# Moving the three-way bf16 split of the softmax row maxima from VectorE to GpSimd, and re-spacing the maxima/shift order and the embed steps

A Trainium2 kernel in raw Bass, reviewed for correctness before it was run.

## The reference

~~~python
import numpy as np
import jax
import jax.numpy as jnp
def _softmax(x, axis=-1):
    return jax.nn.softmax(x, axis=axis)
def _gelu(x):
    return jax.nn.gelu(x, approximate=True)
def _silu(x):
    return jax.nn.silu(x)
def _sigmoid(x):
    return jax.nn.sigmoid(x)
def _layernorm(x, axis=-1, eps=1e-05):
    m = jnp.mean(x, axis=axis, keepdims=True)
    v = jnp.var(x, axis=axis, keepdims=True)
    return (x - m) / jnp.sqrt(v + eps)
def _scatter_add(tgt, idx, src, axis=0):
    return tgt.at[idx].add(src)
def _segment_sum(src, seg, n):
    return jax.ops.segment_sum(src, seg, n)
kernel_name = 'mk_early_fusion_d1_tok_img256_r4_fdeaf4'
def setup_inputs(seed: int=0):
    np.random.seed(seed)
    _w = jnp.asarray
    def _rec_inputs():
        import jax
        import jax.numpy as jnp
        _rk = jax.random.key(seed)
        x = -7.10856e-05 + 0.999911 * jax.random.normal(jax.random.fold_in(_rk, 1), (8, 64, 128, 64), jnp.float32)
        txt = -0.000161634 + 0.479995 * jax.random.normal(jax.random.fold_in(_rk, 2), (8, 32, 64), jnp.float32)
        return (x, txt)
    x, txt = _rec_inputs()
    def _L0_tok_setup():
        import jax, jax.numpy as jnp
        import numpy as np
        PATCH_LEN = 16
        STRIDE = 8
        PAD = 8
        key = jax.random.key(seed)
        k1, k2 = jax.random.split(key)
        x = jax.random.normal(k1, (32, 64, 128, 64), dtype=jnp.float32)
        in_feat = 64 * (PATCH_LEN // 2 + 1) * 2
        W = jax.random.normal(k2, (64, in_feat), dtype=jnp.float32) * 0.02
        return {'x': x, 'W': W}
    _L0_tok_all = _L0_tok_setup()
    _L0_tok_in = {k: v for k, v in _L0_tok_all.items() if k in ('W',)}
    del _L0_tok_all
    def _L0_attn_setup():
        import jax, jax.numpy as jnp
        import numpy as np
        DIM = 64
        NUM_HEADS = 4
        HEAD_DIM = DIM // NUM_HEADS
        SCALE = HEAD_DIM ** (-0.5)
        key = jax.random.key(seed)
        k1, k2, k3, k4 = jax.random.split(key, 4)
        B, N, C = (2, 1024, DIM)
        x = jax.random.normal(k1, (B, N, C), dtype=jnp.float32)
        w_qkv = jax.random.normal(k2, (3 * C, C), dtype=jnp.float32) * C ** (-0.5)
        w_proj = jax.random.normal(k3, (C, C), dtype=jnp.float32) * C ** (-0.5)
        b_proj = jax.random.normal(k4, (C,), dtype=jnp.float32) * 0.02
        return {'x': x, 'w_qkv': w_qkv, 'w_proj': w_proj, 'b_proj': b_proj}
    _L0_attn_all = _L0_attn_setup()
    _L0_attn_in = {k: v for k, v in _L0_attn_all.items() if k in ('w_qkv', 'w_proj', 'b_proj')}
    del _L0_attn_all
    def _L0_ffn_setup():
        import jax, jax.numpy as jnp
        import numpy as np
        B, T, D, H, E = (16, 1024, 64, 128, 8)
        key = jax.random.key(seed)
        ks = jax.random.split(key, 5)
        x = jax.random.normal(ks[0], (B, T, D), dtype=jnp.float32)
        gate_w = jax.random.normal(ks[1], (D, E), dtype=jnp.float32) * 0.02
        gate_b = jnp.zeros((E,), dtype=jnp.float32)
        W1 = jax.random.normal(ks[2], (E, D, H), dtype=jnp.float32) * 0.02
        b1 = jnp.zeros((E, H), dtype=jnp.float32)
        W2 = jax.random.normal(ks[3], (E, H, D), dtype=jnp.float32) * 0.02
        b2 = jnp.zeros((E, D), dtype=jnp.float32)
        return {'x': x, 'gate_w': gate_w, 'gate_b': gate_b, 'W1': W1, 'b1': b1, 'W2': W2, 'b2': b2}
    _L0_ffn_all = _L0_ffn_setup()
    _L0_ffn_in = {k: v for k, v in _L0_ffn_all.items() if k in ('gate_w', 'gate_b', 'W1', 'b1', 'W2', 'b2')}
    del _L0_ffn_all
    return {'x': x, 'txt': txt, 'L0_tok_W': _L0_tok_in['W'], 'L0_attn_w_qkv': _L0_attn_in['w_qkv'], 'L0_attn_w_proj': _L0_attn_in['w_proj'], 'L0_attn_b_proj': _L0_attn_in['b_proj'], 'L0_ffn_gate_w': _L0_ffn_in['gate_w'], 'L0_ffn_gate_b': _L0_ffn_in['gate_b'], 'L0_ffn_W1': _L0_ffn_in['W1'], 'L0_ffn_b1': _L0_ffn_in['b1'], 'L0_ffn_W2': _L0_ffn_in['W2'], 'L0_ffn_b2': _L0_ffn_in['b2']}
def reference(x, txt, L0_tok_W, L0_attn_w_qkv, L0_attn_w_proj, L0_attn_b_proj, L0_ffn_gate_w, L0_ffn_gate_b, L0_ffn_W1, L0_ffn_b1, L0_ffn_W2, L0_ffn_b2):
    import jax
    import jax.numpy as jnp
    def _L0_tok_ref(x, W):
        import jax, jax.numpy as jnp
        import numpy as np
        PATCH_LEN = 16
        STRIDE = 8
        PAD = 8
        B, C, T, V = x.shape
        xp = jnp.pad(x, ((0, 0), (0, 0), (0, PAD), (0, 0)), mode='edge')
        Tp = T + PAD
        N = (Tp - PATCH_LEN) // STRIDE + 1
        idx = jnp.arange(N)[:, None] * STRIDE + jnp.arange(PATCH_LEN)[None, :]
        patches = xp[:, :, idx, :]
        patches = jnp.transpose(patches, (0, 4, 2, 3, 1))
        xf = jnp.fft.rfft(patches, axis=-2, norm='ortho')
        F = xf.shape[-2]
        x_real = xf.real.reshape(B, V, N, F * C)
        x_imag = xf.imag.reshape(B, V, N, F * C)
        x_emb = jnp.concatenate([x_real, x_imag], axis=-1)
        x_emb = x_emb @ W.T
        return x_emb.reshape(B, V * N, -1)
    def _L0_attn_ref(x, w_qkv, w_proj, b_proj):
        import jax, jax.numpy as jnp
        import numpy as np
        DIM = 64
        NUM_HEADS = 4
        HEAD_DIM = DIM // NUM_HEADS
        SCALE = HEAD_DIM ** (-0.5)
        B, N, C = x.shape
        H, D = (NUM_HEADS, HEAD_DIM)
        qkv = x @ w_qkv.T
        qkv = qkv.reshape(B, N, 3, H, D).transpose(2, 0, 3, 1, 4)
        q, k, v = (qkv[0], qkv[1], qkv[2])
        attn = jnp.einsum('bhnd,bhmd->bhnm', q, k) * SCALE
        attn = jax.nn.softmax(attn, axis=-1)
        out = jnp.einsum('bhnm,bhmd->bhnd', attn, v)
        out = out.transpose(0, 2, 1, 3).reshape(B, N, C)
        out = out @ w_proj.T + b_proj
        return out
    def _L0_ffn_ref(x, gate_w, gate_b, W1, b1, W2, b2):
        import jax, jax.numpy as jnp
        import numpy as np
        B, T, D, H, E = (16, 1024, 64, 128, 8)
        Bb, Tt, Dd = x.shape
        Ee = gate_w.shape[1]
        xf = x.reshape(-1, Dd)
        N = xf.shape[0]
        logits = xf @ gate_w + gate_b
        probs = jax.nn.softmax(logits, axis=-1)
        top2_vals, top2_idx = jax.lax.top_k(probs, 2)
        cw = jnp.zeros((N, Ee), dtype=xf.dtype).at[jnp.arange(N)[:, None], top2_idx].add(top2_vals)
        def step(acc, params):
            w1, bb1, w2, bb2, we = params
            h = jax.nn.gelu(xf @ w1 + bb1, approximate=False)
            y = h @ w2 + bb2
            return (acc + we[:, None] * y, None)
        out, _ = jax.lax.scan(step, jnp.zeros_like(xf), (W1, b1, W2, b2, cw.T))
        return out.reshape(Bb, Tt, Dd)
    h = _L0_tok_ref(x, L0_tok_W)
    h = jnp.concatenate([h, txt], axis=1)
    h = h + _L0_attn_ref(_layernorm(h, axis=-1), L0_attn_w_qkv, L0_attn_w_proj, L0_attn_b_proj)
    h = h + _L0_ffn_ref(_layernorm(h, axis=-1), L0_ffn_gate_w, L0_ffn_gate_b, L0_ffn_W1, L0_ffn_b1, L0_ffn_W2, L0_ffn_b2)
    return h
_drawn_inputs = setup_inputs
def setup_inputs(seed=0):
    import zlib
    import numpy as np
    out = dict(_drawn_inputs(seed))
    spreads = {'L0_ffn_gate_b': (0.0, 0.1), 'L0_ffn_b1': (0.0, 0.8), 'L0_ffn_b2': (0.0, 0.1)}
    factors = {'L0_ffn_W1': 7.059, 'L0_ffn_W2': 6.027}
    for name, (base, spread) in spreads.items():
        noise = np.random.default_rng([zlib.crc32(name.encode()), seed]).standard_normal(out[name].shape)
        drawn = base * np.exp(spread * noise) if base else spread * noise
        out[name] = jnp.asarray(drawn.astype(out[name].dtype))
    for name, factor in factors.items():
        out[name] = (out[name] * factor).astype(out[name].dtype)
    return out
~~~

## The kernel before

This version passed the check below.

Parts that the change does not touch are left out, as marked.

~~~python
from contextlib import ExitStack
import concourse.bass as bass
from concourse import mybir
F32 = mybir.dt.float32
BF16 = mybir.dt.bfloat16
I32 = mybir.dt.int32
ALU = mybir.AluOpType
ACT = mybir.ActivationFunctionType
AX = mybir.AxisListType
P = 128
B, C, T, V = 8, 64, 128, 64
TXT = 32
D = 64
PATCH, STRIDE = 16, 8
NPATCH = T // STRIDE
NFREQ = PATCH // 2 + 1
IMG = V * NPATCH
L = IMG + TXT
H, DH = 4, 16
E, HID = 8, 128
PAIRS = B // 2
CH = L // 3
NCH = 3
QTP = IMG // P + 1
LP = QTP * P
KT = IMG // P
HALF = IMG // 2
SCALE = float(DH) ** -0.5
EPS = 1e-5
ROWS = 6 * DH
QC = [slice(0, 3 * P), slice(3 * P, 6 * P), slice(6 * P, L)]
QW = [q.stop - q.start for q in QC]
WQ = max(QW)
UPC = 1 + KT * H
UNITS = NCH * UPC
GROUPS = NCH * KT
TPC = 3
QR = H * TPC
Q_TILES = [TPC, TPC, TPC - 1]
MAX_OF = [2 * H * n + 1 for n in Q_TILES]
MAX_OF[-1] += NCH
MAXU = sum(MAX_OF) + NCH
PARTS = [(0, 0), (0, 1), (1, 0), (0, 2), (1, 1), (2, 0)]
C_ID, C_CENTRE, C_MEAN, C_FOLD, C_ORDER, C_TAIL, C_DFT = 0, 128, 256, 384, 448, 456, 488
TOK_ROWS = 2 * NFREQ
TOK_DIMS = P // TOK_ROWS
TOK_TILES = -(-D // TOK_DIMS)
C_COLS = C_DFT + 2 * 8 * TOK_DIMS
AT_VALUES = [0, 3]
AT_RECIP = 8
AT_NORMALISE = [24, 26, 28]
AT_FINISH = [27, 30, 33]
AT_SPREAD = [0, 2, 2]
AT_STACK = [1, 3]
AT_EMBED = [list(range(34, 49, 2)), list(range(50, 65, 2))]
AT_VARY = [74, 75, 76]
AT_ROOT = [77, 78, 79, 80]
AT_TOKENISE = [AT_EMBED[0][-1], AT_EMBED[1][-1], 66, 68, 70, 72, AT_VARY[-1], 86, 88, 90]
AT_PROJECT = {"odd": [36, 39, 42], "even": [92, 94, 97]}
AT_FIRST = {"project": [0, 2, 4], "values": [8, 11]}
X_CUTS = 4
X_DMAS = 4 * (X_CUTS + 1) + 1
X_EARLY = 14
AT_LOAD = {"first": [2 + 3 * k for k in range(X_DMAS - X_EARLY)], "load": [30 + 3 * k for k in range(X_DMAS)]}
AT_FFN = 60
def max_order():
    order = [(0, 0, 0), (0, 0, 1), (-1, NCH - 1, None)] + [(0, 0, i) for i in range(2, MAX_OF[0])]
    for c in range(1, NCH):
        order += [(0, c, 0), (0, c, 1), (0, c - 1, None)] + [(0, c, i) for i in range(2, MAX_OF[c])]
    return order
MAX_ORDER = max_order()
SHIFT_INDEX = {c: n + (MAXU if d < 0 else 0) for n, (d, c, i) in enumerate(MAX_ORDER) if i is None}
STARTS = [UPC * QW[0] * c for c in range(NCH)] + [UPC * L]
MAX_START = -41 * WQ
def unit_at(time):
    slot, time = divmod(time, STARTS[-1])
    c = max(c for c in range(NCH) if STARTS[c] <= time)
    return UNITS * slot + UPC * c + (time - STARTS[c]) // QW[c]
MAX_PLACE = [unit_at(MAX_START + STARTS[-1] * n // MAXU) for n in range(MAXU)]
LAST_SHIFT = MAX_PLACE[-1] + 1
def hosted(u, this, following):
    found = []
    for d in (0, 1):
        if not (this, following)[d]:
            continue
        for n, (back, c, i) in enumerate(MAX_ORDER):
            if MAX_PLACE[n] + UNITS * d == u and d + back >= 0:
                found.append((d + back, c, i, n - MAXU * back))
    if this and not following and u == LAST_SHIFT:
        found.append((0, NCH - 1, None, SHIFT_INDEX[NCH - 1]))
    return found
PV_LAG = 2 * H
N_SETUP = 13
SHIFT_DMAS = TPC
N_FFN = 8
PRESETS = 23
USES = {"tokenise": 10, "project": 3, "values": 2, "finish": 3}
def build(nc, x, txt, tok_w, w_qkv, w_proj, b_proj, gate_w, gate_b, w1, b1, w2, b2, consts, out):
    with ExitStack() as ctx:
        def sb(name, shape, dt=F32):
            return ctx.enter_context(nc.sbuf_tensor(name, shape, dt))
        def sem(name):
            return ctx.enter_context(nc.semaphore(name))
        recip_rows = nc.dram_tensor("recip_rows", [H, L], F32, kind="Internal").ap()
        cw_dram = nc.dram_tensor("gates_by_expert", [E, B * L], F32, kind="Internal").ap()
# ... lines 106 to 136 left out
        TILES = 2 * KT + 2
# ... lines 138 to 147 left out
        psum = ctx.enter_context(nc.psum_tensor("bank", [P, 8, 512], F32))
# ... lines 149 to 153 left out
        setup_loaded = sem("setup_loaded")
        ffn_loaded = sem("ffn_loaded")
        preset = sem("preset")
        setup_psum = sem("setup_psum")
        setup_done = sem("setup_done")
        x_loaded = sem("x_loaded")
        x_half = [sem("x_half0"), sem("x_half1")]
        side_full = sem("side_full")
        side_free = sem("side_free")
        roots_step = sem("roots_step")
        roots2_step = sem("roots2_step")
        h_copied = sem("h_copied")
        h_stored = sem("h_stored")
        part1_done = sem("part1_done")
        part2_done = sem("part2_done")
        part3_done = sem("part3_done")
        stacked = sem("stacked")
        v_ready = sem("v_ready")
        max_scores = sem("max_scores")
        max_done = sem("max_done")
        neg_max = sem("neg_max")
        neg_step = sem("neg_step")
        shifted = sem("shifted")
        scores_ready = sem("scores_ready")
        exp_done = sem("exp_done")
        pv_done = sem("pv_done")
        o_ready = sem("o_ready")
        o_free = sem("o_free")
        den_moved = sem("den_moved")
        recip_done = sem("recip_done")
        recip_moved = sem("recip_moved")
        recip_spread = sem("recip_spread")
        on_ready = sem("on_ready")
        norm_full = sem("norm_full")
        norm_read = sem("norm_read")
        gate_step = sem("gate_step")
        gate_exp = sem("gate_exp")
        cw_stored = sem("cw_stored")
        cw_loaded = [[sem(f"cw_loaded{i}_{c}") for c in range(NCH)] for i in range(2)]
        hid_full = sem("hid_full")
        gelu_done = sem("gelu_done")
        y_full = sem("y_full")
        y_read = sem("y_read")
# ... lines 197 to 206 left out
        def sb1(name, shape, dt=F32):
            return phase1.enter_context(nc.sbuf_tensor(name, shape, dt))
        def sbe(name, shape, dt=F32):
            return early.enter_context(nc.sbuf_tensor(name, shape, dt, side="right"))
        qk_part = [sbe(f"part{i}", [P, L], BF16) for i in range(3)]
        xt = [sbe(f"x{i}", [P, NPATCH + 1, 4, V]) for i in range(2)]
        text_in = sbe("text_in", [TXT, 2, D])
        h_new = sbe("h_new", [P, L])
        qk_rest = sbe("qk_rest", [P, L])
        qs = [sb_(f"q_stack{i}", [P, H, LP], BF16) for i, sb_ in enumerate((sbe, sb1))]
        ks = [sb_(f"k_stack{i}", [P, H, LP], BF16) for i, sb_ in enumerate((sbe, sb1))]
        v_tiles = [sb1(f"v_tiles{i}", [P, KT, H, 32]) for i in range(2)]
        v_tail = [sb1(f"v_tail{i}", [P, P]) for i in range(2)]
        max_parts = sb1("max_parts", [P, NCH, QR, 3])
        max_tail = sb1("max_tail", [P, NCH])
        negm = sb1("negm", [P, 3, TPC, H])
        neg_rest = sb1("neg_rest", [P, 3, TPC, H])
        neg_part = sb1("neg_part", [P, 3, TPC, 3, H], BF16)
        m_part = sb1("m_part", [3 * QR, P], BF16)
        probs = sb1("probs", [P, 3, H, WQ])
# ... lines 227 to 230 left out
        N_HID, N_PROD, FOLDS, STORES, LAG = 4, 2, 3, 5, 2
        cwb = [ctx.enter_context(nc.sbuf_tensor(f"cwb{i}", [P, E, L], F32, side="right")) for i in range(2)]
# ... lines 233 to 236 left out
        out_tail = [sb(f"out_tail{i}", [TXT, 2, D]) for i in range(2)]
        g_values0 = USES["tokenise"] + USES["project"]
        g_slot0 = g_values0 + USES["values"]
        g_slot1 = g_slot0 + USES["values"] + 2 * USES["project"] + USES["tokenise"]
        per_slot = USES["values"] + USES["finish"] + USES["project"]
        per_round = 2 * per_slot + USES["tokenise"]
        g_epilogue = g_slot1 + 2 * per_round + 2 * per_slot - USES["project"] + USES["finish"]
        def slot_plan(odd, q):
            return (2 * q + 1, g_slot1 + per_round * q) if odd else (2 * q + 2, g_slot1 + per_slot + per_round * q)
        def side_steps(u, stages, b, par, q, g):
            ahead = q + 1 if par else q + 2
            order = []
            for i in range(3):
                if "finish" in stages and u == AT_SPREAD[i]:
                    order.append(("spread", i, b - 1, 1 - par, q, g))
            for i in range(2):
                if "following" in stages and u == AT_STACK[i] + (AT_FIRST["project"][-1] if "first" in stages else 0):
                    order.append(("stack", i, b + 1, 1 - par, q + 1, g))
            if u == AT_RECIP and "finish" in stages:
                order.append(("recip", 0, b - 1, 1 - par, q, g))
            if "load" in stages and u in AT_LOAD["load"]:
                order.append(("load", AT_LOAD["load"].index(u), None, None, q + 2, g))
            if "first" in stages and u in AT_LOAD["first"]:
                order.append(("load", X_EARLY + AT_LOAD["first"].index(u), None, None, 1, g))
            if "first" in stages and u == AT_FFN:
                order.append(("ffn", 0, None, None, None, g))
            for name, stage, at, t, tpar, pair in (
                    ("first", "project", AT_FIRST["project"], b + 1, 1 - par, q + 1),
                    ("first", "values", AT_FIRST["values"], b + 1, 1 - par, q + 1),
                    ("values", "values", AT_VALUES, b + 1, 1 - par, q + 1),
                    ("finish", "finish", AT_FINISH, b - 1, 1 - par, q),
                    ("tokenise", "tokenise", AT_TOKENISE, None, None, q + 2),
                    ("project", "project", AT_PROJECT["odd" if par else "even"], b + 2, par, ahead)):
                if name in stages:
                    if stage == "finish" and u in AT_NORMALISE:
                        order.append(("normalise", AT_NORMALISE.index(u), t, tpar, pair, g))
                    if stage == "tokenise" and u in AT_VARY[:-1]:
                        order.append(("vary", AT_VARY.index(u), None, None, pair, g))
                    if u in at:
                        order.append((stage, at.index(u), t, tpar, pair, g))
                    if stage == "tokenise":
                        for i in range(2):
                            if u in AT_EMBED[i][:-1]:
                                order.append(("embed", (i, AT_EMBED[i].index(u)), None, None, pair, g))
                        if u in AT_ROOT:
                            order.append(("root", 1 + AT_ROOT.index(u), None, None, pair, g))
                    g = g + USES[stage]
            return order
        def max_steps(u, stages, b, par):
            return [("maxima" if i is not None else "shift", (c, i, n), b + d, par ^ d, None, None)
                    for d, c, i, n in hosted(u, True, "following" in stages)]
        NORM = [("centre", 0), ("centre", 1), ("centre", 2), ("roots", 0), ("newton", 0), ("newton", 1), ("newton", 2),
                ("parts", 0), ("scale", 0), ("scale", 1), ("scale", 2), ("gates", 0)] \
            + [("choose", i) for i in range(6)] + [("turn", 0)]
        FIRST_NORM = dict(zip([50, 51, 52, 54, 55, 56, 57, 58, 60, 62, 64, 66, 68, 70, 72, 74, 76, 78, 81],
                              [[step] for step in NORM]))
        NEXT = ("following", "values")
        BESIDE = {0: ("following", "first", "tokenise", "project"), "odd": NEXT + ("load", "project", "finish"),
                  "even": NEXT + ("project", "finish", "tokenise"), 5: NEXT + ("project", "finish"),
                  6: NEXT + ("finish",), 7: ("finish",)}
        def run_phase1(eng, attend_unit, side, after_slot, norm_step=None, weigh_unit=None):
            def slot(b, par, q, g, stages):
                for u in range(UNITS):
                    attend_unit(b, par, u, g)
                    for step in max_steps(u, stages, b, par):
                        side(*step)
                    if weigh_unit:
                        weigh_unit(b, par, u, g)
                    for step in side_steps(u, stages, b, par, q, g):
                        side(*step)
                    if isinstance(b, int) and b == B - 1 and norm_step:
                        for name, i in FIRST_NORM.get(u, []):
                            norm_step(eng, name, i, 0)
                after_slot(b, par)
            for i in range(USES["tokenise"]):
                for j in range(7 if i < 2 else 0):
                    side("embed", (i, j), None, None, 0, 0)
                for j in range(2 if i == 6 else 0):
                    side("vary", j, None, None, 0, 0)
                side("tokenise", i, None, None, 0, 0)
                for j in range(4 if i == 6 else 0):
                    side("root", 1 + j, None, None, 0, 0)
            for i in range(USES["project"]):
                side("project", i, 0, 0, 0, USES["tokenise"])
            for i in range(2):
                side("stack", i, 0, 0, 0, 0)
            for i in range(USES["values"]):
                side("values", i, 0, 0, 0, g_values0)
            for u in range(MAX_PLACE[0], 0):
                for _, c, i, n in hosted(u, True, False):
                    side("maxima" if i is not None else "shift", (c, i, n), 0, 0, None, None)
            slot(0, 0, -1, g_slot0, BESIDE[0])
            for q in range(2):
# ... lines 330 to 355 left out
        def max_slot(t, c, i, n):
            if isinstance(t, int) and t == B - 1 and (c, i) == (NCH - 1, None):
                return MAXU * B - 1, 0, MAXU * B - 1
            t, n = (t + 1, n - MAXU) if n >= MAXU else (t, n)
            at = MAXU * t + n - 1
            if isinstance(t, int) and t == 0:
                at = n if n < 2 else n - 1
                return at, n % 3, at - 1 if n in (3, 4) else at - 2
            return at, n % 3, at if n == 0 else at - 2
        ROOT_STEPS = 16
        chunk = [slice(c * CH, (c + 1) * CH) for c in range(NCH)]
        NORM_TILES = [slice(P * t, min(P * t + P, L)) for t in range(KT + 1)]
        WIDE = 3 * P
        wide = [slice(WIDE * i, min(WIDE * i + WIDE, L)) for i in range(NCH)]
        def token_variances(bank, squares, part):
            for t in range(3 * part, 3 * part + 3):
                tokens = NORM_TILES[t]
                rows = slice(0, tokens.stop - tokens.start)
                last = nc.tensor.matmul(bank[rows, 2 * t:2 * t + 2], squares[:, tokens], mean[:, 0:P:D],
                                        start=True, stop=True)
            return last
        def first_guess(dve, bank, done, n):
            v, t = root_work[:, 0, :], root_work[:, 1, :]
            base = ROOT_STEPS * n
            full, tail = slice(0, 2 * KT), slice(2 * KT, 2 * KT + 2)
            nc.vector.tensor_scalar(v[:, full], bank[:, full], EPS, None, ALU.add).then_inc(done, 1)
            nc.vector.tensor_scalar(v[0:TXT, tail], bank[0:TXT, tail], EPS, None, ALU.add).then_inc(done, 1)
# ... lines 383 to 387 left out
        def newton_step(dve, k, done, n):
            v, t, y = root_work[:, 0, :], root_work[:, 1, :], roots[:, :]
            step = ROOT_STEPS * n + 4 + 3 * k
            dve.wait_ge(done, step)
            nc.vector.tensor_tensor(t, y, y, ALU.mult).then_inc(done, 1)
            dve.wait_ge(done, step + 1)
            nc.vector.scalar_tensor_tensor(out=t, in0=v, scalar=-0.5, in1=t, op0=ALU.mult, op1=ALU.mult)\
              .then_inc(done, 1)
            dve.wait_ge(done, step + 2)
            nc.vector.scalar_tensor_tensor(out=y, in0=t, scalar=1.5, in1=y, op0=ALU.add, op1=ALU.mult)\
              .then_inc(done, 1)
        def split_roots(dve, done, n):
            t, y = root_work[:, 1, :], roots[:, :]
            step = ROOT_STEPS * n + 13
            dve.wait_ge(done, step)
            nc.vector.tensor_copy(root_part[:, 0, :], y).then_inc(done, 1)
            dve.wait_ge(done, step + 1)
            nc.vector.tensor_tensor(t, y, root_part[:, 0, :], ALU.subtract).then_inc(done, 1)
            dve.wait_ge(done, step + 2)
            nc.vector.tensor_copy(root_part[:, 1, :], t).then_inc(done, 1)
            dve.wait_ge(done, step + 3)
            return nc.vector.tensor_tensor(root_part[:, 2, :], t, root_part[:, 1, :], ALU.subtract)
        def spread_roots(bank, i):
# ... lines 411 to 421 left out
        PER_PAIR = NCH * E
        NORM_FILLS = 2 * NCH + 3
        ROOTS, GATES, TURN = NCH, 2 * NCH + 1, 2 * NCH + 2
        CHOICE = 17
# ... lines 426 to 443 left out
        CHOOSE = [
# ... lines 445 to 512 left out
        def norm_tensor(pe, name, i, p):
# ... lines 514 to 519 left out
            if name == "centre":
                if i == 0:
                    if p == 0:
                        pe.wait_ge(max_done, MAXU * B)
                    elif p == 1:
                        pe.wait_ge(side_free, g_epilogue)
# ... lines 526 to 548 left out
        def store_gates(sp, p):
# ... lines 550 to 556 left out
            sp.wait_ge(cw_stored, 16 * 3 * (p + 1))
        def load_x(eng, pair, k):
            if k < 4 * X_CUTS:
                (bp, th), cut = divmod(k // X_CUTS, 2), k % X_CUTS
# ... lines 561 to 594 left out
        AT_NORM = {}
        for m, step in zip([0, 1, 2, 3, 4, 4, 5, 5, 6, 7, 8, 9, 10, 11, 12, 13, 14, 15, 16], NORM):
            AT_NORM.setdefault(m, []).append(step)
        AT_FOLD = [4, 9, 12]
        AT_CLOSE = {3: ("recip", 0), 6: ("normalise", 0), 7: ("normalise", 1), 8: ("normalise", 2),
                    13: ("finish", 0), 15: ("finish", 1), 17: ("finish", 2)}
        def run_phase2(eng, product, norm_step, fold_step, close_step=None, norm_first=False):
            for p in range(PAIRS):
                for m in range(PER_PAIR):
# ... lines 604 to 613 left out
                    if p > 0 and m in AT_FOLD:
                        fold_step(p - 1, AT_FOLD.index(m))
        with nc.Block() as block:
            @block.sync
            def _(sp):
                load_first_x(sp)
                def stack_parts(t, par, products):
                    for n in products:
                        a, k = PARTS[n]
                        rows = slice(n, ROWS, len(PARTS))
                        sp.dma_start(qs[par][rows, :, 0:L], qk_part[a][0:D, :]).then_inc(stacked, 16)
                        if t > 0:
                            sp.dma_start(ks[par][rows, :, 0:L], qk_part[k][D:P, :]).then_inc(stacked, 16)
                def attend_unit(b, par, u, g):
                    pass
                def side(stage, i, t, par, pair, g):
                    if (stage, i) == ("spread", 0):
                        sp.wait_ge(o_free, NCH * (t + 1))
# ... lines 632 to 661 left out
                    elif stage == "load":
                        if i == 0:
                            sp.wait_ge(side_free, g)
                        load_x(sp, pair, i)
                    elif stage == "ffn":
                        load_ffn(sp)
                    elif stage == "tokenise" and isinstance(pair, int) and pair == 0 and i == 3:
                        freed(sp, 2, g)
                        sp.dma_start(h_res[:, :], h_new[:, :]).then_inc(h_copied, 16)
                    elif stage == "finish" and i == 2 and par == 1:
                        freed(sp, 2, g)
                        sp.dma_start(h2_all[:, bass.ds(pair, 1), :].rearrange("p o l -> p (o l)"), h_res[:, :])\
                          .then_inc(h_stored, 16)
                        if not (isinstance(t, int) and t == B - 1):
                            sp.wait_ge(h_stored, 16 * (pair + 1))
                            sp.dma_start(h_res[:, :], h_new[:, :]).then_inc(h_copied, 16)
                run_phase1(nc.sync, attend_unit, side, lambda b, par: None,
# ... lines 679 to 697 left out
                side("spread", 1, B - 1, 1, PAIRS - 1, g_epilogue)
                side("spread", 2, B - 1, 1, PAIRS - 1, g_epilogue)
                load_gates(0, range(2, NCH))
                for p in range(PAIRS):
                    if p > 0:
                        store(p - 1)
                    if p + 1 < PAIRS:
                        store_gates(sp, p + 1)
                        load_gates(p + 1)
                    if p == 0:
                        side("finish", USES["finish"] - 1, B - 1, 1, PAIRS - 1, g_epilogue)
                store(PAIRS - 1)
                sp.wait_ge(out_stored, 16 * STORES * PAIRS)
            @block.gpsimd
            def _(pool):
                def side(stage, i, t, par, pair, g):
                    if stage == "project":
                        pool.wait_ge(part2_done, NCH * t + i + 1)
                        at_least(pool, stacked, 16 * 12 * t)
                        nc.gpsimd.tensor_tensor(qk_part[2][:, chunk[i]], qk_rest[:, chunk[i]], qk_part[1][:, chunk[i]],
                                                ALU.subtract).then_inc(part3_done, 1)
                    elif stage == "normalise":
                        pool.wait_ge(recip_spread, 16 * H * (t + 1))
                        pool.wait_ge(side_free, g)
                        nc.gpsimd.tensor_tensor(on[:, chunk[i]], ot[par][:, chunk[i]], recip[:, chunk[i]], ALU.mult)\
                          .then_inc(on_ready, 1)
                run_phase1(nc.gpsimd, lambda b, par, u, g: None, side, lambda b, par: None)
                def product(p, c, e):
                    n = PER_PAIR * p + E * c + e
                    dst = acc[p % 2][:, chunk[c]]
                    if (c, e) == (0, 0):
                        at_least(pool, out_full, FOLDS * (p - 1))
                    pool.wait_ge(y_read, n + 1)
                    if e > 0:
                        pool.wait_ge(summed, n)
                    nc.gpsimd.tensor_tensor(dst, h2_all[:, p, chunk[c]] if e == 0 else dst, prod[:, n % N_PROD, :],
                                            ALU.add).then_inc(summed, 1)
                run_phase2(nc.gpsimd, product, lambda eng, name, i, p: None, lambda p, i: None, side)
            @block.scalar
            def _(act):
                act.dma_start(cst[:, :], consts).then_inc(setup_loaded, 16)
                for n, (first, dims) in enumerate(((0, TOK_DIMS * (TOK_TILES - 1)), (TOK_DIMS * (TOK_TILES - 1), D))):
                    rows = tok_w[first:dims, :].rearrange("(n d) (r c) -> (d r) n c", c=C, n=TOK_TILES - 1 if n == 0 else 1)
                    act.dma_start(tok_in[0:rows.shape[0], (TOK_TILES - 1) * n:(TOK_TILES - 1) * n + rows.shape[1], :], rows).then_inc(setup_loaded, 16)
# ... lines 742 to 756 left out
                for i in range(2):
                    rows = slice(D * i, D * i + D)
                    nc.scalar.activation(vT[rows, i, :], banks[0][rows, P:P + D], ACT.Copy)
                nc.scalar.activation(biases[:, :], banks[0][:, 2 * P:2 * P + 2 * E], ACT.Copy)
# ... lines 761 to 764 left out
                def attend_unit(b, par, u, g):
# ... lines 766 to 777 left out
                    if r == 6 and qc > 0:
                        evacuate_o(b, par, qc - 1)
                def side(stage, i, t, par, pair, g):
                    if stage == "project":
                        bank = full(act, i, g)
                        at_least(act, stacked, 16 * 12 * t)
                        nc.scalar.activation(qk_part[0][:, chunk[i]], bank[:, 0:CH], ACT.Copy).then_inc(part1_done, 1)
                    elif (stage, i, t) == ("stack", 0, 0):
                        act.wait_ge(part1_done, NCH)
                        act.wait_ge(part2_done, NCH)
                        act.wait_ge(part3_done, NCH)
                        for n, (_, k) in enumerate(PARTS):
                            act.dma_start(ks[par][n:ROWS:len(PARTS), :, 0:L], qk_part[k][D:P, :]).then_inc(stacked, 16)
                    elif stage == "values":
# ... lines 792 to 796 left out
                        else:
                            for h in range(H):
                                rows = slice(32 * h, 32 * h + 32)
                                last = nc.scalar.activation(v_tail[par][rows, 32 * h:32 * h + DH], bank[rows, 0:DH], ACT.Copy)
                            last.then_inc(side_free, 1)
                    elif stage == "tokenise" and i in (0, 2):
                        bank = full(act, i, g)
                        at_least(act, h_copied, 16 * pair)
                        cols, n = (slice(0, HALF), HALF) if i == 0 else (slice(IMG, L), TXT)
                        nc.scalar.activation(h_new[:, cols], bank[:, 0:n], ACT.Copy).then_inc(side_free, 1)
                    elif stage == "tokenise" and 3 <= i < 6:
                        c = i - 3
                        bank = full(act, i, g)
# ... lines 810 to 832 left out
            def _(dve):
# ... lines 834 to 836 left out
                for i in range(2):
                    nc.vector.memset(v_tiles[i][:, :, :, :], 0.0).then_inc(preset, 1)
                    nc.vector.memset(v_tail[i][:, :], 0.0).then_inc(preset, 1)
                    nc.vector.memset(ks[i][ROWS:ROWS + 3, :, :], 1.0).then_inc(preset, 1)
                nc.vector.memset(negm[:, :, :, :], 0.0).then_inc(preset, 1)
                nc.vector.memset(neg_part[:, :, :, :, :], 0.0).then_inc(preset, 1)
                nc.vector.memset(recip[:, :], 0.0).then_inc(preset, 1)
                dve.wait_ge(preset, 12)
# ... lines 845 to 855 left out
                def side(stage, i, t, par, pair, g):
# ... lines 857 to 860 left out
                    elif stage == "maxima":
                        c, i, n = i
                        at, place, _ = max_slot(t, c, i, n)
                        nt = Q_TILES[c]
                        full_units = 2 * H * nt
                        dve.wait_ge(max_scores, at + 1)
                        src = max_bank[place]
                        parts = max_parts[:, c, :, :].rearrange("p (k h) n -> p k h n", h=H)
                        if i < full_units:
                            h, j = divmod(i // 2, nt)
                            nc.vector.tensor_reduce(max_parts[:, c, H * j + h, i % 2:i % 2 + 1], src[:, :], AX.X, ALU.max)\
                              .then_inc(max_done, 1)
                        elif i == full_units:
                            nc.vector.tensor_reduce(max_parts[:, c, 0:H * nt, 2],
                                                    src[:, 0:H * nt * TXT].rearrange("p (e l) -> p e l", l=TXT),
                                                    AX.X, ALU.max).then_inc(max_done, 1)
                        else:
                            e = i - full_units - 1
                            nc.vector.tensor_reduce(max_tail[:, e:e + 1], src[:, 0:CH], AX.X, ALU.max)\
                              .then_inc(max_done, 1)
                        if i == MAX_OF[c] - 1:
                            dve.wait_ge(max_done, at + 1)
                            step = 4 * (NCH * t + c)
                            kinds = slice(0, 1) if c < NCH - 1 else slice(1, 3)
                            last = nc.vector.tensor_reduce(negm[:, kinds.start, 0:nt, :], parts[:, 0:nt, :, :], AX.X,
                                                           ALU.max, negate=True)
                            if c == NCH - 1:
                                for h in range(H):
                                    rows = slice(32 * h, 32 * h + 32)
                                    last = nc.vector.tensor_reduce(negm[rows, 2, nt, h:h + 1], max_tail[rows, :],
                                                                   AX.X, ALU.max, negate=True)
                            last.then_inc(neg_step, 1)
                            dve.wait_ge(neg_step, step + 1)
                            nc.vector.tensor_copy(neg_part[:, kinds, :, 0, :], negm[:, kinds, :, :]).then_inc(neg_step, 1)
                            dve.wait_ge(neg_step, step + 2)
                            nc.vector.tensor_tensor(neg_rest[:, kinds, :, :], negm[:, kinds, :, :],
                                                    neg_part[:, kinds, :, 0, :], ALU.subtract).then_inc(neg_step, 1)
                            dve.wait_ge(neg_step, step + 3)
                            nc.vector.tensor_copy(neg_part[:, kinds, :, 1, :], neg_rest[:, kinds, :, :]).then_inc(neg_step, 1)
                            dve.wait_ge(neg_step, step + 4)
                            nc.vector.tensor_tensor(neg_part[:, kinds, :, 2, :], neg_rest[:, kinds, :, :],
                                                    neg_part[:, kinds, :, 1, :], ALU.subtract).then_inc(neg_max, 1)
                    elif stage == "shift":
                        c = i[0]
                        at, place, _ = max_slot(t, *i)
                        k = NCH * t + c
                        dve.wait_ge(max_scores, at + 1)
                        at_least(dve, shifted, 16 * SHIFT_DMAS * k)
                        nc.vector.tensor_copy(m_part[:, :], max_bank[place][0:3 * QR, 0:P]).then_inc(max_done, 1)
                    elif stage == "project":
                        dve.wait_ge(part1_done, NCH * t + i + 1)
                        at_least(dve, part3_done, NCH * t)
                        at_least(dve, stacked, 16 * 12 * t)
                        nc.vector.tensor_tensor(qk_rest[:, chunk[i]], step_bank(i, g)[:, 0:CH], qk_part[0][:, chunk[i]],
                                                ALU.subtract).then_inc(side_free, 1)
                        freed(dve, i, g)
                        nc.vector.tensor_copy(qk_part[1][:, chunk[i]], qk_rest[:, chunk[i]]).then_inc(part2_done, 1)
                    elif stage == "tokenise" and i == 1:
                        bank = full(dve, i, g)
                        at_least(dve, h_copied, 16 * pair)
                        nc.vector.tensor_copy(h_new[:, HALF:IMG], bank[:, :]).then_inc(side_free, 1)
                    elif stage == "tokenise" and i == 6:
                        first_guess(dve, full(dve, i, g), roots_step, pair)
                    elif stage == "root" and i < 4:
                        newton_step(dve, i - 1, roots_step, pair)
                    elif stage == "root":
                        split_roots(dve, roots_step, pair).then_inc(side_free, 1)
                    elif stage == "tokenise" and i > 6:
                        bank, tokens = full(dve, i, g), wide[i - 7]
                        nc.vector.tensor_tensor(xn[:, tokens], xc[:, tokens], bank[:, 0:tokens.stop - tokens.start],
                                                ALU.mult).then_inc(side_free, 1)
                    elif stage == "finish":
                        bank = full(dve, i, g)
                        rows = slice(D * par, D * par + D)
                        dve.wait_ge(h_copied, 16 * (pair + 1))
                        dve.wait_ge(ffn_loaded, 16 * N_FFN)
                        nc.vector.scalar_tensor_tensor(out=h_res[rows, chunk[i]], in0=bank[rows, 0:CH],
# ... lines 938 to 959 left out
            def _(pe):
# ... lines 961 to 1009 left out
                def weigh_unit(b, par, u, g):
                    chunk_of, step = divmod(u - PV_LAG, UPC)
                    if chunk_of >= 0 and step % H == 0 and step < H * KT:
                        heads_times_v(b, par, KT * chunk_of + step // H, g)
                def embed(bank, half, part):
                    next_block, t4 = divmod(part, 4)
                    first = NPATCH // 2 * half + next_block
# ... lines 1017 to 1020 left out
                    return last
                def side(stage, i, t, par, pair, g):
                    rows = None if par is None else slice(D * par, D * par + D)
                    if stage == "maxima":
# ... lines 1025 to 1052 left out
                    if stage == "shift":
                        c = i[0]
                        at, place, free = max_slot(t, *i)
                        pe.wait_ge(max_done, free)
                        pe.wait_ge(neg_max, NCH * t + c + 1)
                        bank = max_bank[place]
                        last = nc.tensor.matmul(bank[0:3 * QR, 0:P],
# ... lines 1060 to 1067 left out
                    if stage == "embed":
                        half, part = i
                        if part == 0:
                            if pair == 0:
                                pe.wait_ge(x_half[half], 16 * (4, 9)[half])
                            elif half == 0:
                                pe.wait_ge(x_loaded, 16 * X_DMAS * pair)
                            if not all_free(half, g):
                                freed(pe, half - 1, g)
# ... lines 1077 to 1186 left out
_INS = ["x", "txt", "L0_tok_W", "L0_attn_w_qkv", "L0_attn_w_proj", "L0_attn_b_proj", "L0_ffn_gate_w",
        "L0_ffn_gate_b", "L0_ffn_W1", "L0_ffn_b1", "L0_ffn_W2", "L0_ffn_b2"]
def kernel(**inputs):
# ... lines 1190 to 1195 left out
    args = [nc.dram_tensor(n, a.shape, mybir.dt.from_np(a.dtype), kind="ExternalInput").ap() for n, a in arrays.items()]
    out = nc.dram_tensor("out_0", (B, L, D), F32, kind="ExternalOutput").ap()
# ... lines 1198 to 1200 left out
~~~

## The change

The change takes the four small operations that split the negated row maxima into three bf16 parts off VectorE's queue and gives them to GpSimd. A new semaphore `neg_found` hands over `negm`, and `neg_step` and `neg_max` keep the chain in order. Because the result now arrives later, each `shift` step is placed after three maxima of the next chunk (`SHIFT_AFTER = 3`) instead of two, so that TensorE does not stall on it. The embed parts are issued two per unit, and their list entries now come ahead of the tokenise step that closes each half.

~~~diff
--- before.py
+++ after.py
@@ -51,9 +51,9 @@
 AT_NORMALISE = [24, 26, 28]
 AT_FINISH = [27, 30, 33]
 AT_SPREAD = [0, 2, 2]
 AT_STACK = [1, 3]
-AT_EMBED = [list(range(34, 49, 2)), list(range(50, 65, 2))]
+AT_EMBED = [[34, 34, 38, 38, 42, 42, 46, 46], [50, 50, 54, 54, 58, 58, 62, 62]]
 AT_VARY = [74, 75, 76]
 AT_ROOT = [77, 78, 79, 80]
 AT_TOKENISE = [AT_EMBED[0][-1], AT_EMBED[1][-1], 66, 68, 70, 72, AT_VARY[-1], 86, 88, 90]
 AT_PROJECT = {"odd": [36, 39, 42], "even": [92, 94, 97]}
@@ -62,12 +62,13 @@
 X_DMAS = 4 * (X_CUTS + 1) + 1
 X_EARLY = 14
 AT_LOAD = {"first": [2 + 3 * k for k in range(X_DMAS - X_EARLY)], "load": [30 + 3 * k for k in range(X_DMAS)]}
 AT_FFN = 60
+SHIFT_AFTER = 3
 def max_order():
-    order = [(0, 0, 0), (0, 0, 1), (-1, NCH - 1, None)] + [(0, 0, i) for i in range(2, MAX_OF[0])]
+    order = [(0, 0, i) for i in range(SHIFT_AFTER)] + [(-1, NCH - 1, None)] + [(0, 0, i) for i in range(SHIFT_AFTER, MAX_OF[0])]
     for c in range(1, NCH):
-        order += [(0, c, 0), (0, c, 1), (0, c - 1, None)] + [(0, c, i) for i in range(2, MAX_OF[c])]
+        order += [(0, c, i) for i in range(SHIFT_AFTER)] + [(0, c - 1, None)] + [(0, c, i) for i in range(SHIFT_AFTER, MAX_OF[c])]
     return order
 MAX_ORDER = max_order()
 SHIFT_INDEX = {c: n + (MAXU if d < 0 else 0) for n, (d, c, i) in enumerate(MAX_ORDER) if i is None}
 STARTS = [UPC * QW[0] * c for c in range(NCH)] + [UPC * L]
@@ -171,8 +172,9 @@
         v_ready = sem("v_ready")
         max_scores = sem("max_scores")
         max_done = sem("max_done")
         neg_max = sem("neg_max")
+        neg_found = sem("neg_found")
         neg_step = sem("neg_step")
         shifted = sem("shifted")
         scores_ready = sem("scores_ready")
         exp_done = sem("exp_done")
@@ -269,16 +271,18 @@
                     ("project", "project", AT_PROJECT["odd" if par else "even"], b + 2, par, ahead)):
                 if name in stages:
                     if stage == "finish" and u in AT_NORMALISE:
                         order.append(("normalise", AT_NORMALISE.index(u), t, tpar, pair, g))
+                    if stage == "tokenise":
+                        for i in range(2):
+                            for part, at_part in enumerate(AT_EMBED[i][:-1]):
+                                if u == at_part:
+                                    order.append(("embed", (i, part), None, None, pair, g))
                     if stage == "tokenise" and u in AT_VARY[:-1]:
                         order.append(("vary", AT_VARY.index(u), None, None, pair, g))
                     if u in at:
                         order.append((stage, at.index(u), t, tpar, pair, g))
                     if stage == "tokenise":
-                        for i in range(2):
-                            if u in AT_EMBED[i][:-1]:
-                                order.append(("embed", (i, AT_EMBED[i].index(u)), None, None, pair, g))
                         if u in AT_ROOT:
                             order.append(("root", 1 + AT_ROOT.index(u), None, None, pair, g))
                     g = g + USES[stage]
             return order
@@ -715,8 +719,22 @@
                         pool.wait_ge(part2_done, NCH * t + i + 1)
                         at_least(pool, stacked, 16 * 12 * t)
                         nc.gpsimd.tensor_tensor(qk_part[2][:, chunk[i]], qk_rest[:, chunk[i]], qk_part[1][:, chunk[i]],
                                                 ALU.subtract).then_inc(part3_done, 1)
+                    elif stage == "maxima" and i[1] == MAX_OF[i[0]] - 1:
+                        c = i[0]
+                        k = NCH * (t + 1 if i[2] >= MAXU else t) + c
+                        kinds = slice(0, 1) if c < NCH - 1 else slice(1, 3)
+                        pool.wait_ge(neg_found, k + 1)
+                        nc.gpsimd.tensor_copy(neg_part[:, kinds, :, 0, :], negm[:, kinds, :, :]).then_inc(neg_step, 1)
+                        pool.wait_ge(neg_step, 3 * k + 1)
+                        nc.gpsimd.tensor_tensor(neg_rest[:, kinds, :, :], negm[:, kinds, :, :],
+                                                neg_part[:, kinds, :, 0, :], ALU.subtract).then_inc(neg_step, 1)
+                        pool.wait_ge(neg_step, 3 * k + 2)
+                        nc.gpsimd.tensor_copy(neg_part[:, kinds, :, 1, :], neg_rest[:, kinds, :, :]).then_inc(neg_step, 1)
+                        pool.wait_ge(neg_step, 3 * k + 3)
+                        nc.gpsimd.tensor_tensor(neg_part[:, kinds, :, 2, :], neg_rest[:, kinds, :, :],
+                                                neg_part[:, kinds, :, 1, :], ALU.subtract).then_inc(neg_max, 1)
                     elif stage == "normalise":
                         pool.wait_ge(recip_spread, 16 * H * (t + 1))
                         pool.wait_ge(side_free, g)
                         nc.gpsimd.tensor_tensor(on[:, chunk[i]], ot[par][:, chunk[i]], recip[:, chunk[i]], ALU.mult)\
@@ -879,28 +897,17 @@
                             nc.vector.tensor_reduce(max_tail[:, e:e + 1], src[:, 0:CH], AX.X, ALU.max)\
                               .then_inc(max_done, 1)
                         if i == MAX_OF[c] - 1:
                             dve.wait_ge(max_done, at + 1)
-                            step = 4 * (NCH * t + c)
                             kinds = slice(0, 1) if c < NCH - 1 else slice(1, 3)
                             last = nc.vector.tensor_reduce(negm[:, kinds.start, 0:nt, :], parts[:, 0:nt, :, :], AX.X,
                                                            ALU.max, negate=True)
                             if c == NCH - 1:
                                 for h in range(H):
                                     rows = slice(32 * h, 32 * h + 32)
                                     last = nc.vector.tensor_reduce(negm[rows, 2, nt, h:h + 1], max_tail[rows, :],
                                                                    AX.X, ALU.max, negate=True)
-                            last.then_inc(neg_step, 1)
-                            dve.wait_ge(neg_step, step + 1)
-                            nc.vector.tensor_copy(neg_part[:, kinds, :, 0, :], negm[:, kinds, :, :]).then_inc(neg_step, 1)
-                            dve.wait_ge(neg_step, step + 2)
-                            nc.vector.tensor_tensor(neg_rest[:, kinds, :, :], negm[:, kinds, :, :],
-                                                    neg_part[:, kinds, :, 0, :], ALU.subtract).then_inc(neg_step, 1)
-                            dve.wait_ge(neg_step, step + 3)
-                            nc.vector.tensor_copy(neg_part[:, kinds, :, 1, :], neg_rest[:, kinds, :, :]).then_inc(neg_step, 1)
-                            dve.wait_ge(neg_step, step + 4)
-                            nc.vector.tensor_tensor(neg_part[:, kinds, :, 2, :], neg_rest[:, kinds, :, :],
-                                                    neg_part[:, kinds, :, 1, :], ALU.subtract).then_inc(neg_max, 1)
+                            last.then_inc(neg_found, 1)
                     elif stage == "shift":
                         c = i[0]
                         at, place, _ = max_slot(t, *i)
                         k = NCH * t + c
~~~

## The check

The check is the build for the chip, then a run in the instruction-level simulator with its race detector on. The run must end, and the outputs must be finite and agree with the reference within bounds. The ways it can end:

A. it passes
B. a data race: two accesses to the same memory (SBUF, PSUM or DRAM) that nothing orders, a PSUM bank conflict among them
C. a semaphore race: a wait that different increments can meet, or an increment or clear that is not ordered with a wait and can change what the wait sees
D. deadlock or hang: instructions wait on each other for ever, whether the build finds the cycle, the simulator stops, or the run times out
E. NaN or inf turns up in an output or on the way
F. wrong values: finite, but they differ from the reference by more than the check allows
G. a read of memory that was never written or still holds another tile's data, or an access out of bounds
H. the build refuses the kernel: no space, an operand or instruction that the hardware rules do not allow, or a check of the builder such as low-precision accumulation
I. the chip stops the program with an error

## The review, before the run

**GpSimd split.**
- VectorE raises `neg_found` once per (t, c), and the pool waits `k + 1` with `k = NCH * t + c`. Maxima always carry n < MAXU, because only the shift has `back = -1`, so the `t + 1` arm is never taken.
- `neg_step` gains three per k, and the waits `3*k+1`, `3*k+2` and `3*k+3` fit. Every GpSimd read-after-write has a wait. `neg_max` still gains one per k, as `pe.wait_ge(neg_max, NCH * t + c + 1)` expects.

**Reuse of `negm`, `neg_part`, `neg_rest` (safe).**
- Chunks 0 and 1 share kind 0. Between the last maximum of k and that of k+1, VectorE runs shift k and waits on `max_scores`.
- TensorE raises that after waiting on `neg_max`, so the pool has finished reading `negm`. The shift matmul has also read `neg_part` before `neg_found` rises again.
- The VectorE memsets precede `neg_found` through `dve.wait_ge(preset, 12)`.

**Operands (safe).** The access patterns are the ones VectorE used. GpSimd touches only SBUF here, and it already does a mixed fp32/bf16 subtract in `project`.

**Embed order (safe).** Parts 0 to 6 fall at 34,34,38,38,42,42,46 and 50,50,54,54,58,58,62. Tokenise 0 and 1 fall at 46 and 62, and the embed entries are appended first. The use count g is unchanged.

**Deadlock.** All engines walk the same unit order, and every new wait is on an earlier step. MAXU = 25+25+20+3 = 73. The chunk 0 and 1 shifts sit at n = 29 and 55, still before their chunks start (time about -1900 < 0, and about 10512 < 12672).

**`max_slot` (least trusted).** It turns an order index n into a semaphore index `at`, a bank `n % 3` and a release count. The change does not touch it. For t = 0 the previous slot's shift is absent, and the function encodes where the hole is:

`at = n if n < 2 else n - 1`
`return at, n % 3, at - 1 if n in (3, 4) else at - 2`

That matches a hole at n = 2. With `SHIFT_AFTER = 3` the hole is at n = 3, and n = 2 is now the real maximum (0, 0, 2). `MAX_PLACE` puts n = 0, 1, 2 at units -50, -49, -47. All are in the prologue with integer t = 0, so this branch is taken:

| n | true index | `at` | bank | VectorE waits `max_scores` ≥ |
|---|---|---|---|---|
| 0 | 0 | 0 | 0 | 1 |
| 1 | 1 | 1 | 1 | 2 |
| 2 | 2 | **1** | 2 | **2 (needs 3)** |
| 4 | 3 | 3 | 1 | 4 |
| 5 | 4 | 4 | 2 | 5 |

For n = 2, `dve.wait_ge(max_scores, at + 1)` is already met by the second score matmul. The `tensor_reduce` of `max_bank[2]` is therefore not ordered after TensorE's third write. The prologue contains only max steps here, so no other semaphore covers it.

The release is wrong too. At n = 5 TensorE reuses bank 2 with free = `at - 2` = 2, while the read of n = 2 is the third `max_done`. TensorE may write bank 2 while VectorE still reads it. The Trainium skill's PSUM page says the hardware does not arbitrate such an overlap on one bank and quadrant.

From n = 6 on the numbers fit again (n = 7 needs 4 and gets 4). For t ≥ 1 the shift at n = 3 is present, so `MAXU * t + n - 1` is right. The final shift waits for everything.

**Which failure comes first.** TensorE needs no release for n = 2 and probably runs ahead, since two 512-wide reductions take longer than two matmuls. VectorE would then usually see valid bytes, so NaN or an unwritten read is less likely than a race report on the PSUM bank.

Chances: A 3, B 88, C 2, D 1, E 1, F 2, G 2, H 1, I 0.

Forecast: B

## The result

The version failed with a data race.

~~~text
PsumBankConflict: PSUM bank conflict (core 0): DVE READ(bank) and the earlier PE WRITE(bank) both use PSUM bank 6, partitions 0-31, and nothing orders them: the earlier instruction is PE instruction #141 and engine DVE is only synchronized with PE instructions through #140. Two engines may not access one 2048-byte PSUM bank within the same 32-partition quadrant at the same time, reads included and whether or not their bytes overlap (here partitions 0-127 on PE and 0-127 on DVE): the bank is one single-ported RAM per partition and the hardware does not arbitrate. On trn2 the NEFF runs to completion and NRT reports TRAINIUM_NC_ERROR_TYPE_PSUM_COLLISION (NRT_EXEC_COMPLETED_WITH_ERR, code 1004), a colliding read can return corrupted data and a colliding Activation or DVE write is mostly dropped; measured for every pairing of a PE write, an Activation read or write and a DVE read or write in one block, clean across quadrants and across banks. Order the two with a semaphore wait, or put them on different banks. (neuron-cc's scheduler fences such pairs, in a pass concourse does not run; Tile serializes the accesses to each PSUM bank.)
Prior Instruction I-6032 :  PE Matmult out=[dt.float32@bank_set+3072:[[4096, 128], [1, 512]]] in=[dt.bfloat16@k_stack0_set:[[4608, 96], [1, 512]], dt.bfloat16@q_stack0_set+128:[[4608, 96], [1, 128]]] start_tensor_calc=True stop_tensor_calc=True tile_size=(128, 128) tile_position=(0, 0)  update:S[max_scores]++1
Current Instruction I-3609 : DVE TensorReduce wait:S[max_scores]>=2 out=[dt.float32@max_parts_set+12:[[108, 128], [1, 1]]] in=[dt.float32@bank_set+3072:[[4096, 128], [1, 512]]] op=AluOpType.max axis=AxisListType.X  update:S[max_done]++1
~~~

## The repair

A later version passed the same check. Against the failing version:

~~~diff
--- before.py
+++ after.py
@@ -357,20 +357,20 @@
             return step_bank(i, g)
         def freed(eng, i, g):
             at_least(eng, side_free, g + i + 1)
         def max_slot(t, c, i, n):
             if isinstance(t, int) and t == B - 1 and (c, i) == (NCH - 1, None):
                 return MAXU * B - 1, 0, MAXU * B - 1
             t, n = (t + 1, n - MAXU) if n >= MAXU else (t, n)
             at = MAXU * t + n - 1
             if isinstance(t, int) and t == 0:
-                at = n if n < 2 else n - 1
-                return at, n % 3, at - 1 if n in (3, 4) else at - 2
+                at = n if n < SHIFT_AFTER else n - 1
+                return at, n % 3, at - 1 if n in (SHIFT_AFTER + 1, SHIFT_AFTER + 2) else at - 2
             return at, n % 3, at if n == 0 else at - 2
         ROOT_STEPS = 16
         chunk = [slice(c * CH, (c + 1) * CH) for c in range(NCH)]
         NORM_TILES = [slice(P * t, min(P * t + P, L)) for t in range(KT + 1)]
         WIDE = 3 * P
         wide = [slice(WIDE * i, min(WIDE * i + WIDE, L)) for i in range(NCH)]
         def token_variances(bank, squares, part):
             for t in range(3 * part, 3 * part + 3):
                 tokens = NORM_TILES[t]
@@ -716,19 +716,19 @@
             def _(pool):
                 def side(stage, i, t, par, pair, g):
                     if stage == "project":
                         pool.wait_ge(part2_done, NCH * t + i + 1)
                         at_least(pool, stacked, 16 * 12 * t)
                         nc.gpsimd.tensor_tensor(qk_part[2][:, chunk[i]], qk_rest[:, chunk[i]], qk_part[1][:, chunk[i]],
                                                 ALU.subtract).then_inc(part3_done, 1)
                     elif stage == "maxima" and i[1] == MAX_OF[i[0]] - 1:
                         c = i[0]
-                        k = NCH * (t + 1 if i[2] >= MAXU else t) + c
+                        k = NCH * t + c
                         kinds = slice(0, 1) if c < NCH - 1 else slice(1, 3)
                         pool.wait_ge(neg_found, k + 1)
                         nc.gpsimd.tensor_copy(neg_part[:, kinds, :, 0, :], negm[:, kinds, :, :]).then_inc(neg_step, 1)
                         pool.wait_ge(neg_step, 3 * k + 1)
                         nc.gpsimd.tensor_tensor(neg_rest[:, kinds, :, :], negm[:, kinds, :, :],
                                                 neg_part[:, kinds, :, 0, :], ALU.subtract).then_inc(neg_step, 1)
                         pool.wait_ge(neg_step, 3 * k + 2)
                         nc.gpsimd.tensor_copy(neg_part[:, kinds, :, 1, :], neg_rest[:, kinds, :, :]).then_inc(neg_step, 1)
                         pool.wait_ge(neg_step, 3 * k + 3)
~~~

## Which parts matter

Each of these was run through the same check:

- only the part of the repair at lines 366 to 367 (from `at = n if n < 2 else n - 1`) of the failing version: passed the check
- only the part of the repair at lines 725 to 725 (from `k = NCH * (t + 1 if i[2] >= MAXU else t) + c`) of the failing version: failed with a data race, as before

## Why

**The fault.** `SHIFT_AFTER = 3` moves every `shift` in `MAX_ORDER` one place later, but `max_slot` still holds the old place as literals:

`at = n if n < 2 else n - 1`
`return at, n % 3, at - 1 if n in (3, 4) else at - 2`

For t = 0 these lines turn the order index n into the step's rank. `max_scores` and `max_done` both count by that rank. The entry `(-1, NCH - 1, None)` has no previous slot at t = 0, and `hosted` drops it through `d + back >= 0`. The order index n therefore has a hole at that entry, which the ranks do not count. Before the change the hole was at n = 2. After it the hole is at n = 3, and n = 2 is the real maximum (0, 0, 2).

**How the message comes about.** For (0, 0, 2) the function returns `at = 1`, bank index 2. VectorE then executes `dve.wait_ge(max_scores, at + 1)`, a wait for 2. That value is already reached after the second score matmul, while the scores for this step are the third.

The tool text fits this throughout:
- The reduce carries `wait:S[max_scores]>=2`.
- Its output is `max_parts_set+12`. With 3 entries per (j, h), that is `H * j + h` = 4 and `i % 2` = 0, so h = 0, j = 1 and i = 2.
- The matmul reads `q_stack0_set+128`, query tile 1, and columns 0 to 511 of `k_stack0`.
- Both use `bank_set+3072`, and 3072 / 512 = 6, the reported bank.
- VectorE is synchronized through PE #140, and the write is #141.

**A second slip in the same lines.** At n = 5 (rank 4, bank index 2) TensorE must wait until the read at n = 2 is done, which is the third `max_done`. The old test `n in (3, 4)` misses n = 5 and gives `at - 2` = 2. The run stopped at the first conflict, so this one was never reported.

**The repair.** `at = n if n < SHIFT_AFTER else n - 1` gives n = 2 the rank 2, so VectorE waits for 3, which is the matmul it reads. `n in (SHIFT_AFTER + 1, SHIFT_AFTER + 2)` gives n = 4 and n = 5 the releases 2 and 3, which are the previous readers of banks 1 and 2. This is a cure: the waits at n = 2, n = 4 and n = 5 now name the steps they depend on.

The run with only lines 366 to 367 passed. The run with only line 725 failed as before. The `k` line has nothing to do with the fault: `hosted` gives a maximum an n below `MAXU`, since `back` is 0, so the arm with `t + 1` is never taken. The new line computes the same value.

**Not implicated.** The passing run of lines 366 to 367 keeps the GpSimd split, `neg_found`, the `3 * k` counts and the new embed order as they were in the failing version.

**Not settled.** The two literals were only repaired together. Whether the n = 5 release alone would have been reported is not run. Neither is whether any value would have come out wrong.

## On a chip

It could do harm: the Trainium skill's page "PSUM — Partial Sum Buffer" says the hardware does not arbitrate a TensorE write against a VectorE read of one bank and quadrant, that the run ends with status 1004, and that the colliding read mostly gets wrong data. Here the harm depends on timing, because VectorE first has two other reductions to do while TensorE may already have finished the third matmul; no chip run is shown.

## The review in hindsight

The review named the cause and the right letter. The deciding step was to test the unchanged `max_slot` against the new order: "With `SHIFT_AFTER = 3` the hole is at n = 3, and n = 2 is now the real maximum (0, 0, 2)". The table then gave the wait that the tool printed, `max_scores` at 2 where 3 is needed, on the third score matmul.

It also closed the routes that could have ordered the pair anyway. `MAX_PLACE` puts these steps in the prologue's loop over units below 0, with integer t = 0, and that loop issues nothing but max steps.

Its remark that the `t + 1` arm in the GpSimd code "is never taken" agrees with the run in which the repair of that line alone still failed. The n = 5 release it listed is sound arithmetic and is covered by the repair, but no run isolates it.

## What to carry to other kernels

When a change moves an entry in a schedule, search the unchanged code for functions that turn a schedule index into a semaphore count, and look for literals that stand for the old place. Write out the first few indices, with the entries missing on the first trip, against the true rank, the wait for data and the release of the bank. A wait that is one too low need not deadlock anything and may never show in timing. It can still leave a PSUM bank unordered between TensorE and VectorE, so give the place one named constant and use it everywhere.
